# A change to a kernel

A Trainium2 kernel in raw Bass. Each change is traced through the code before it is run; then its result is given, and at the end why.

## The inputs

From the reference program:

~~~python
kernel_name = 'mk_gnn_resnorm_d4_gnn_r64_a272b0'
~~~

The reference program's inputs, by name, type and shape:

~~~text
x: float32 [100000, 48]
src: int32 [50000]
dst: int32 [50000]
edge_attr_48: float32 [50000, 48]
edge_type_8: int32 [50000]
edge_weight: float32 [50000]
edge_weight1: float32 [50000, 1]
L0_gnn_eps: float32 [1]
L2_gnn_weight1: float32 [8, 48, 48]
L2_gnn_weight2: float32 [8, 48, 48]
L2_gnn_bias1: float32 [48]
L2_gnn_bias2: float32 [48]
L3_gnn_theta_w: float32 [48, 48]
L3_gnn_theta_b: float32 [48]
L3_gnn_phi_w: float32 [48, 48]
L3_gnn_phi_b: float32 [48]
~~~

## The kernel

This version passes the check below. Parts that the changes do not touch are left out, as marked.

~~~python
import concourse.bass as bass
from concourse import mybir
from contextlib import ExitStack
F32, I32, F16, BF16 = mybir.dt.float32, mybir.dt.int32, mybir.dt.float16, mybir.dt.bfloat16
ALU, ACT, AX = mybir.AluOpType, mybir.ActivationFunctionType, mybir.AxisListType
N, E, F, R = 100000, 50000, 48, 8
P, T = 128, 4
GE = P * T
U = 4
LU = (4, 4, 2)
NG = -(-E // (GE * U)) * U
NT = NG // U
# ... lines 13 to 15 left out
XW = F + 1
HP = 125
LINE = N // HP
HALF = LINE // 2
# ... lines 20 to 25 left out
RS = 64
XL = RS + F
RK = XL + R + 1
# ... lines 29 to 34 left out
TW, PW, MW = 4 * F + 1, 2 * F + 1, 2 * F + 3
# ... lines 36 to 40 left out
def wait(eng, sem, value):
    if not isinstance(value, int) or value > 0:
        eng.wait_ge(sem, value)
# ... lines 44 to 71 left out
def mid(ap, rows):
    return ap.unsqueeze(2).to_broadcast([ap.shape[0], rows, F])
def gnn(nc, a, out):
    ctx = ExitStack()
    with ctx:
        def sb(name, shape, dt=F32):
            return ctx.enter_context(nc.sbuf_tensor(name, shape, dt))
        def pair(name, shape, dt=F32):
            return [sb(f"{name}{b}", shape, dt) for b in range(2)]
        def sem(name):
            return ctx.enter_context(nc.semaphore(name))
# ... lines 83 to 107 left out
        ident = sb("ident", [P, P])
        bias1 = sb("bias1", [P, RC])
        bias2 = sb("bias2", [P, F])
        bias2c = sb("bias2c", [P, F])
        w1 = sb("w1", [RK, R * F])
        w2 = sb("w2", [P, RC, XL])
        theta = sb("theta", [F, F])
        phi = sb("phi", [F, F])
# ... lines 116 to 122 stand in the diff
        bm = sb("bm", [P, 1])
        lneps = sb("lneps", [P, 1])
        eps100 = sb("eps100", [P, 1])
        zrow = sb("zrow", [1, TW])
        less = sb("less", [1, 1])
        iota1 = sb("iota1", [P, GE])
        far = sb("far", [P, T])
        src = sb("src", [P, NC], I32)
        outf = sb("outf", [P, NC])
        real = sb("real", [P, NC])
        w9 = sb("w9", [P, NC])
        fixed3 = sb("fixed3", [P, K3, NG * T * 5], BF16)
        iota_h = sb("iota_h", [P, GE], F16)
        count = [sb(f"count{k}", [1, 1], I32) for k in range(3)]
        def col(ap, g):
            return ap[:, bass.ds(g * T, T)]
        def rows(table, g, base=0):
# ... lines 140 to 147 left out
        def slots(name, shape, dt=F32, n=U, scope=ctx):
            return [scope.enter_context(nc.sbuf_tensor(f"{name}{s}", shape, dt)) for s in range(n)]
# ... lines 150 to 153 left out
        bank = [ctx.enter_context(nc.psum_tensor(f"bank{b}", [P, GE], F32)) for b in range(8)]
        def wide(ps, w, n=T):
            return ps[:, 0:n * w].rearrange("p (t w) -> p t w", w=w)
        def slot(ap, t):
            return ap.rearrange("f (p t) -> f p t", t=T)[:, :, t]
# ... lines 159 to 173 left out
            def part(work, i, s, k, end=None):
                if (end is not None and k <= end) or (end is None and not begun(i, s, k)):
                    return
                work(*back(i, s, k))
# ... lines 178 to 182 left out
        turns, turns_of, back, begun, part, drained = loops(U)
        def flat(rows_sb):
            return rows_sb[:, :, :].rearrange("p t f -> p (t f)")
# ... lines 186 to 191 stand in the diff
                last = nc.tensor.transpose(dst_ps[:, t, 0:w], slot(cols_sb[0:w, :], t), ident[0:w, 0:w])
            return last
        def gather(s, table, dst, width, col0=0):
# ... lines 195 to 221 left out
        def fr(name, shape, dt=F32):
            return front.enter_context(nc.sbuf_tensor(name, shape, dt))
# ... lines 224 to 226 left out
        def fr(name, shape, dt=F32):
            return counting.enter_context(nc.sbuf_tensor(name, shape, dt))
# ... lines 229 to 233 left out
        with ExitStack() as scope:
            def sc(name, shape, dt=F32):
                return scope.enter_context(nc.sbuf_tensor(name, shape, dt))
            dr, dp, dn, kind = (sc(n, [NG, GE], I32) for n in ("dr", "dp", "dn", "kind"))
            at_i, one_i, steps_i = sc("at_i", [NG, GE], I32), sc("one_i", [P, GE], I32), sc("steps_i", [P, LINE], I32)
            dst, nxt, kind_c, ei, whole_i = (sc(n, [P, NC], I32) for n in ("dst", "nxt", "kind_c", "ei", "whole_i"))
            norm_c, t1, over = (sc(n, [P, NC]) for n in ("norm_c", "t1", "over"))
            same, keepr, penr = (sc(n, [NG, GE]) for n in ("same", "keepr", "penr"))
            hot = [sc(f"hot{r}", [NG, GE]) for r in range(R)]
            firsts = [sc(f"firsts{b}", [1, 256]) for b in range(2)]
            carry = sc("carry", [NG, 1])
            line_first = [dram(f"line_first{b}", (NG,)) for b in range(2)]
            s_kind, s_hot, s_w1, s_pm, s_const, s_col, s_chain, s_ei, s_keep, s_rows, s_ends, s_first, s_carry = (
                sem(n) for n in ("s_kind", "s_hot", "s_w1", "s_pm", "s_const", "s_col", "s_chain", "s_ei", "s_keep",
                                 "s_rows", "s_ends", "s_first", "s_carry"))
            consts = [(ident, "ident"), (bias1, "bias1"), (theta, "thetaT"), (phi, "phiT"), (above, "above")]
            wide_consts = [(bias2, "bias2"), (eps0, "eps")]
            cols = [(dst, "dst"), (src, "src"), (nxt, "nxt"), (w9, "ew"), (kind_c, "kind"), (norm_c, "norm")]
            shifts = [1 << k for k in range(9)]
            with nc.Block() as block:
                @block.sync
                def _(sp):
                    for t, n in cols:
# ... lines 257 to 261 left out
                    for t, n in consts:
                        sp.dma_start(t[:], a[n]).then_inc(s_const, 16)
                    sp.wait_ge(s_w1, 1)
                    sp.dma_start(w1[0:F, :], a["w1"]).then_inc(s_const, 16)
                    sp.dma_start(w1[XL:RK, :], a["apart"]).then_inc(s_const, 16)
# ... lines 267 to 275 stand in the diff
                    sp.wait_ge(s_ends, 1)
                    sp.dma_start(line_first[0].rearrange("(g e) -> g e", e=1), ends[1][:, 0:1]).then_inc(s_first, 16)
                    sp.wait_ge(s_first, 16)
                    sp.dma_start(firsts[0][0:1, 0:NG], line_first[0].rearrange("(o g) -> o g", o=1)).then_inc(s_first, 16)
# ... lines 280 to 284 left out
                    sp.dma_start(edge_keep[0:1, :].rearrange("o (g e) -> (o g) e", e=GE), keepr[:, :]).then_inc(s_rows, 16)
                    sp.dma_start(edge_keep[1:2, :].rearrange("o (g e) -> (o g) e", e=GE), penr[:, :]).then_inc(s_rows, 16)
                    sp.wait_ge(s_hot, 1)
                    for r in range(R):
                        sp.dma_start(onehot[r:r + 1, :].rearrange("o (g e) -> (o g) e", e=GE), hot[r][:, :]).then_inc(s_rows, 16)
# ... lines 290 to 296 stand in the diff
                @block.gpsimd
                def _(pool):
                    nc.gpsimd.iota(at_i[:, :], pattern=[[1, GE]], base=1, channel_multiplier=GE).then_inc(s_ei, 1)
                    nc.gpsimd.iota(steps_i[:, :], pattern=[[1, LINE]], base=0, channel_multiplier=0).then_inc(s_ei, 1)
                    nc.gpsimd.iota(ei[:, :], pattern=[[GE, NG + 2], [1, T]], base=1, channel_multiplier=T).then_inc(s_ei, 1)
                    nc.gpsimd.iota(one_i[:, :], pattern=[[1, GE]], base=1, channel_multiplier=0).then_inc(s_ei, 1)
                @block.vector
                def _(dve):
# ... lines 305 to 311 stand in the diff
                    nc.vector.memset(zrow[:, :], 0.0)
                    nc.vector.memset(less[:, :], -1.0)
                    nc.vector.memset(far[:, :], FAR)
# ... lines 315 to 361 left out
                    nc.vector.tensor_copy(fv[:, :, 4], kind_c[:, :])
                    dc.then(nc.vector.tensor_tensor(t1[:, :], dst[:, :], nxt[:, :], ALU.is_equal))
                    dc.then(nc.vector.tensor_scalar(t1[:, :], t1[:, :], FAR, None, ALU.mult))
# ... lines 365 to 371 stand in the diff
                    dc.then(nc.vector.tensor_scalar(bias2c[:, :], bias2[:, :], 0.0, None, ALU.max))
                    dc.then(nc.vector.tensor_reduce(bm[:, :], bias2c[:, :], AX.X, ALU.add))
                    dc.then(nc.vector.tensor_scalar(bm[:, :], bm[:, :], 1.0 / F, None, ALU.mult))
                    dc.then(nc.vector.tensor_scalar(bias2c[:, :], bias2c[:, :], bm[:, :], None, ALU.subtract))
                    nc.vector.tensor_tensor(thi[0:F, :], theta[:, :], ident[0:F, 0:F], ALU.add)
# ... lines 377 to 387 left out
        with Scope(nc) as scope:
            def sc(name, shape, dt=F32):
                return scope.enter_context(nc.sbuf_tensor(name, shape, dt))
            zeros = sc("zeros", [P, ZW])
            flat_lists = lists.rearrange("k l -> (k l)").rearrange("(q l) -> q l", l=LZ)
            hot_no = [sc(f"hot_no{b}", [P, T, P], F16) for b in range(2)]
            hot_at = [sc(f"hot_at{b}", [P, T, LINE], F16) for b in range(2)]
            marks = [sc(f"marks{b}", [P, T]) for b in range(2)]
            run_end_c = sc("run_end_c", [P, NG * T])
            upto, ones = sc("upto", [HP, LINE]), sc("ones", [HP, HALF])
            below_line = sc("below_line", [HP, 1])
            psC = [bank[b][0:HP, 0:HALF] for b in range(2)]
            psO = bank[2][0:HP, 0:1]
            rest, line_pos, high_pos = sc("rest", [P, NG * T * 5]), sc("line_pos", [HP, LINE]), sc("high_pos", [HP, LINE], BF16)
# ... lines 402 to 405 left out
            with nc.Block() as block:
# ... lines 407 to 427 left out
                def _(act):
                    def mark(i, b):
                        g = i * 2 + b
                        wait(act, s_hots, g - 1)
                        nc.scalar.copy(marks[b][:, :], col(line_at, g)).then_inc(s_mark, 1)
# ... lines 433 to 439 left out
                    nc.scalar.copy(fixed[:, 0:NG * T * 5].rearrange("p (c w) -> p c w", w=5)[:, :, 0], run_end_c[:, :]).then_inc(s_fixed, 1)
# ... lines 441 to 460 left out
                def _(dve):
                    fin, term = Chain(dve, s_fin, 4).turn(0), Chain(dve, s_term, 4).turn(0)
                    nc.vector.memset(zeros[:, :], 0.0).then_inc(s_zeros, 1)
                    fin.then(nc.vector.memset(ones[:, :], 1.0))
                    def compare(i, b):
                        g = i * 2 + b
                        wait(dve, s_count, g - 1)
                        nc.vector.tensor_tensor(hot_no[b][:, :, :], steps_h[:, 0:P].unsqueeze(1).to_broadcast([P, T, P]), col(line_no, g).unsqueeze(2).to_broadcast([P, T, P]), ALU.is_equal)
# ... lines 469 to 486 left out
                    nc.vector.tensor_tensor_scan(upto[:, 0:HALF], ones[:, :], psC[0], 0.0, ALU.mult, ALU.add).then_inc(s_upto, 1)
                    dve.wait_ge(s_upto, 1)
                    nc.vector.tensor_tensor_scan(upto[:, HALF:LINE], ones[:, :], psC[1], upto[:, HALF - 1:HALF], ALU.mult, ALU.add).then_inc(s_upto, 1)
# ... lines 490 to 503 left out
        with Scope(nc) as scope:
            def sc(name, shape, dt=F32):
                return scope.enter_context(nc.sbuf_tensor(name, shape, dt))
# ... lines 507 to 523 left out
            with nc.Block() as block:
# ... lines 525 to 543 left out
                def _(act):
# ... lines 545 to 557 left out
                    def keep_x(i, s):
                        act.wait_ge(s_nx[s], 32 * i + 32)
                        wait(act, s_tw[s], 32 * i)
                        nc.scalar.copy(wt[s][:, :, 0:F], nx[s][:, :, :]).then_inc(s_xc, 1)
                    def ends_of(i, s):
                        nc.scalar.copy(wt[s][:, :, NW - 2:NW], node_pos[:, bass.ds((i * U + s) * ROWS, ROWS), :]).then_inc(s_pc, 1)
# ... lines 564 to 580 left out
                def _(dve):
# ... lines 582 to 621 left out
                    def second_rows(i, s):
# ... lines 623 to 630 left out
                        nc.vector.tensor_tensor(nd[b][:, :, :], wt[s][:, :, F:2 * F], bias2c[0:HP, :].unsqueeze(1).to_broadcast([HP, ROWS, F]), ALU.add).then_inc(s_c2, 1)
# ... lines 632 to 641 left out
        with Scope(nc) as scope:
# ... lines 643 to 652 left out
            wl, em, eu, er, es, place = (
                scope.enter_context(nc.sbuf_tensor(n, [P, T], F32)) for n in ("wl", "em", "eu", "er", "es", "place"))
            psT, psR, psC = bank[0:2], [wide(z, MW) for z in bank[2:4]], bank[4:6]
# ... lines 656 to 664 left out
            with nc.Block() as block:
                @block.sync
                def _(sp):
                    for s in range(U):
                        sp.dma_start(kb[s][PW:MW, :], a["keep_tail"]).then_inc(s_kt, 16)
                    def load(i, s):
# ... lines 671 to 674 left out
                        sp.dma_start(kb[s][0:2 * F, :], edge_keep[0:1, bass.ds(g * GE, GE)].to_broadcast([2 * F, GE])).then_inc(s_kb[s], 16)
# ... lines 676 to 699 left out
                def _(act):
                    def stage(i, s):
                        g = i * U + s
                        wait(act, s_g[s], i * 16 * T)
                        nc.scalar.copy(ib[s][:, 0:T], col(src, g)).then_inc(s_stage, 1)
# ... lines 705 to 707 left out
                    def record(i, s):
# ... lines 709 to 714 left out
                        nc.scalar.copy(rec[s][:, :, :, 1:6], fixed3[:, :, bass.ds(g * T * 5, T * 5)].rearrange("p k (t w) -> p k t w", w=5)).then_inc(s_rec, 1)
                        act.dma_start(cells(lone_rows, g, 0, 0, PW), gb[s][:, :, F:F + PW]).then_inc(s_lsw[s], 16)
                    def from_rows(i, s):
# ... lines 718 to 720 left out
                        nc.scalar.copy(cr[b][:, :, :], psR[b][:, :, PW - 1:MW]).then_inc(s_cr, 1)
                        wait(act, s_tbw[b], 32 * (i * 2 + s // 2))
                        nc.scalar.copy(tb[b][:, :, F:2 * F], psR[b][:, :, F:2 * F]).then_inc(s_cr, 1)
                    def unpack(i, s):
# ... lines 725 to 727 left out
                        nc.scalar.copy(packed[b][:, :], psC[b][0:6, :]).then_inc(s_packed, 1)
                    def relued(i, s):
# ... lines 730 to 733 left out
                        wait(act, s_cols, g - 1)
                        nc.scalar.activation(act0[b][:, :, 0:F], msg[b][:, :, :], ACT.Relu)
                        nc.scalar.copy(act0[b][:, :, 2 * F:MW], fl[s][:, :].unsqueeze(2).to_broadcast([P, T, 3])).then_inc(s_relu, 1)
# ... lines 737 to 760 left out
                def _(pe):
# ... lines 762 to 768 left out
                    def columns(i, s):
# ... lines 770 to 774 left out
                        to_columns(psT[b], act0[b], MW).then_inc(s_cols, 1)
                    def sums(i, s):
# ... lines 777 to 781 left out
                        to_rows(psR[b], scan[b], MW).then_inc(s_rows, 1)
# ... lines 783 to 788 left out
                def _(dve):
# ... lines 790 to 793 left out
                    def run_end(i, s):
                        g = i * U + s
                        epi.turn(g)
                        dve.wait_ge(s_rows, g + 1)
                        nc.vector.scalar_tensor_tensor(out=ey[:, :, :], in0=dst_rows(g), scalar=c[:, :], in1=psR[s % 2][:, :, 0:F], op0=ALU.mult, op1=ALU.add).then_inc(s_sum, 1)
# ... lines 799 to 814 left out
                    def body(i, s):
# ... lines 816 to 826 left out
                        wait(dve, s_cols, g - 1)
# ... lines 828 to 831 left out
                        dve.wait_ge(s_cols, g + 1)
                        dve.wait_ge(s_kb[s], (i + 1) * 32)
                        dve.wait_ge(s_kt, 16 * U)
                        wait(dve, s_rows, g - 1)
# ... lines 836 to 846 left out
        def preparation(k, scope):
            def lt(name):
                return scope.enter_context(nc.sbuf_tensor(f"{name}{k}", [NG, GE], F32))
            tiles = [lt(f"line_{n}") for n in ("now", "before", "after", "keep", "pen", "kind")]
            hot = [lt(f"line_hot{r}_") for r in range(R)] if k == 0 else []
            ones = [scope.enter_context(nc.sbuf_tensor(f"{n}{k}", [1, 1], F32)) for n in ("total", "extra")]
            marks = [scope.sem(f"p{k}_{n}") for n in ("in", "total", "out", "cnt", "keep", "end", "hot")]
            return tiles, hot, ones, marks
# ... lines 855 to 903 left out
        with Scope(nc) as scope:
            def st(name, w, n=2):
                return slots(name, [P, T, w], n=n, scope=scope)
            def sets(names, shape, k):
                return [scope.enter_context(nc.sbuf_tensor(f"{n}{k}_", shape, F32)) for n in names]
            xa, ls, rt = st("xa", PW, U), st("lsb", XL, U), st("rt", 2 * F, U)
            x2d, x3d, xo = st("x2d", F, U), st("x3d", F, U), st("xob", F, U)
            ob = slots("ob", [P, T], I32, scope=scope)
            own_row = slots("own_row", [P, T], scope=scope)
            xT = slots("bxT", [RK, GE], scope=scope)
            nb, kp = slots("nb", [F, GE], scope=scope), slots("kp", [XL, GE], scope=scope)
            hm = [slots(f"hm{b}", [P, GE], n=RC, scope=scope) for b in range(2)]
            mw, sc, dT = (slots(n, [w, GE], n=2, scope=scope) for n, w in (("mw", F), ("sc", XL), ("dT", RS)))
            big = {k: sets(("by", "bd", "bq"), [P, T, F], k) for k in (2, 3, 4)}
            few = {k: sets(("bm", "bu", "br", "bs"), [P, T], k) for k in (2, 3, 4)}
            psT, psH, psM, psR, psD = bank[0], bank[2:5], bank[5], wide(bank[6], P), bank[7]
            psTh = wide(bank[7], F)
            s_xa, s_ls, s_oh, s_nb, s_kb, s_kp, s_x2w, s_x3w, s_rtw = (
                [scope.sem(f"b_{n}{s}") for s in range(U)] for n in (
                    "xa", "ls", "oh", "nb", "kb", "kp", "x2w", "x3w", "rtw"))
            s_o = [sem(f"b_o{s}") for s in range(U)]
            parent_no, parent = slots("parent_no", [P, T], scope=scope), st("parent", PW, U)
# ... lines 926 to 934 stand in the diff
            first_list = preparation(0, scope)
            s_cen, s_sq, s_var, s_std, s_ln = ({k: scope.sem(f"b_{n}{k}") for k in (2, 3, 4)} for n in ("cen", "sq", "var", "std", "ln"))
            with nc.Block() as block:
                @block.sync
                def _(sp):
                    sp.wait_ge(s_ones, 1)
                    def load(i, s):
# ... lines 942 to 944 left out
                        wait(sp, s_cols, g - U + 1)
                        sp.dma_start(ls[s][:, :, 0:F], cells(lone_rows, g, 0, 0, F)).then_inc(s_ls[s], 16)
                        sp.dma_start(ls[s][:, :, RS:XL], cells(lone_rows, g, 0, F, 2 * F)).then_inc(s_ls[s], 16)
                        wait(sp, s_m, g - U + 1)
                        sp.sem_inc(sp_turn, 1)
                        sp.dma_start(xT[s][XL:RK, :], onehot[:, bass.ds(g * GE, GE)]).then_inc(s_oh[s], 16)
                        wait(sp, s_mw, g - U + 1)
                        sp.dma_start(nb[s][:, :], a["norm_row"][bass.ds(g * GE, GE)].partition_broadcast(F)).then_inc(s_nb[s], 16)
                        wait(sp, s_scan2, g - U + 1)
                        sp.dma_start(kb[s][0:F, :], edge_keep[0:1, bass.ds(g * GE, GE)].to_broadcast([F, GE])).then_inc(s_kb[s], 16)
                        wait(sp, s_scan3, g - U + 1)
                        sp.dma_start(kp[s][RS:XL, :], edge_keep[1:2, bass.ds(g * GE, GE)].to_broadcast([F, GE])).then_inc(s_kp[s], 16)
                    def store_x2(i, s):
                        g = i * U + s
                        sp.wait_ge(s_x2, g + 1)
                        sp.dma_start(rows(layer[2], g, OFF + 1), flat(x2d[s])).then_inc(s_x2w[s], 16)
# ... lines 961 to 966 stand in the diff
                        sp.wait_ge(s_x3, g + 1)
                        sp.dma_start(rows(layer[3], g, OFF + 1), flat(x3d[s])).then_inc(s_x3w[s], 16)
                    def load_numbers(i, s):
# ... lines 970 to 973 left out
                    def store_parents(i, s):
# ... lines 975 to 977 left out
                        sp.dma_start(rows(parent_rows, g), flat(parent[s])).then_inc(s_pw[s], 16)
# ... lines 979 to 991 left out
                    for s in range(U):
                        for done in (s_x2w, s_rtw, s_x3w, s_pw):
                            sp.wait_ge(done[s], 16 * NT)
                @block.scalar
                def _(act):
# ... lines 997 to 1004 left out
                    def copy_x(i, s):
                        g = i * U + s
                        act.wait_ge(s_cols, g + 1)
                        wait(act, s_m, g - U + 1)
                        nc.scalar.copy(xT[s][0:XL, :], psT[0:XL, :]).then_inc(s_xT, 1)
                    def copy_d(i, s):
                        g, b = i * U + s, s % 2
                        act.wait_ge(s_d, g + 1)
                        wait(act, s_th, g - 1)
                        nc.scalar.copy(dT[b][0:F, :], psD[0:F, :]).then_inc(s_dT, 1)
                    def hidden(i, s):
                        g, b = i * U + s, s % 2
                        wait(act, s_m, g - 1)
                        for q in range(RC):
                            act.wait_ge(s_h, RC * g + q + 1)
                            nc.scalar.activation(hm[b][q][:, :], psH[q][:, :], ACT.Relu, bias=bias1[:, q:q + 1]).then_inc(s_h1, 1)
                    def copy_rows(i, s):
                        g = i * U + s
# ... lines 1023 to 1029 stand in the diff
                        nc.scalar.copy(ib[s][:, 0:T], parent_no[s][:, :]).then_inc(s_pi, 1)
                    def body(i, s, end=None):
                        part(copy_x, i, s, 0, end)
                        part(number, i, s, 1, end)
# ... lines 1034 to 1043 left out
                    act.wait_ge(s_ones, 1)
# ... lines 1045 to 1070 left out
                def _(pe):
                    def columns(i, s):
                        g = i * U + s
                        pe.wait_ge(s_ls[s], (i + 1) * 32)
                        wait(pe, s_xT, g)
                        pe.sem_inc(pe_turn, 1)
                        to_columns(psT, ls[s], XL).then_inc(s_cols, 1)
                    def second(i, s):
                        g, b = i * U + s, s % 2
                        pe.wait_ge(s_h1, RC * (g + 1))
                        wait(pe, s_mw, g)
                        wait(pe, s_scan3, g)
                        pe.sem_inc(pe_turn, 1)
                        nc.tensor.matmul(psM[0:XL, :], pmt[:, :], xT[s][:, :], start=True, stop=False)
                        for q in range(RC):
                            last = nc.tensor.matmul(psM[0:XL, :], w2[:, q, :], hm[b][q][:, :], start=False, stop=q == RC - 1)
                        last.then_inc(s_m, 1)
                    def cols_d(i, s):
                        g = i * U + s
# ... lines 1090 to 1096 stand in the diff
                        pe.wait_ge(s_oh[s], (i + 1) * 16)
                        pe.sem_inc(pe_turn, 1)
                        for q in range(RC):
                            wait(pe, s_h1, RC * (g - 1) + q + 1)
                            nc.tensor.matmul(psH[q][:, :], w1[:, q * P:(q + 1) * P], xT[s][:, :], start=True, stop=True).then_inc(s_h, 1)
                    def own(i, s):
                        g, b = i * U + s, s % 2
# ... lines 1104 to 1120 stand in the diff
                        part(cols_d, i, s, 3, end)
                        part(first, i, s, 0, end)
                        part(own, i, s, 3, end)
                        part(sums, i, s, 1, end)
                    pe.wait_ge(s_ones, 1)
                    drained(pe, body, 3)
                @block.vector
                def _(dve):
                    ln = {k: Chain(dve, s_ln[k], n) for k, n in ((2, 3), (3, 3), (4, 2))}
                    nc.vector.memset(zeros[:, :], 0.0)
                    for z in ls:
                        nc.vector.memset(z[:, :, F:RS], 0.0)
                    for b in range(2):
                        nc.vector.memset(sc[b][32:RS, :], 1.0)
                        last = nc.vector.memset(dT[b][32:RS, :], 1.0)
                    last.then_inc(s_ones, 1)
                    prepare_lines(dve, 0, first_list)
                    dve.wait_ge(s_ones, 1)
# ... lines 1139 to 1164 left out
                    def weigh(i, s):
                        g, b = i * U + s, s % 2
                        dve.wait_ge(s_m, g + 1)
                        dve.wait_ge(s_nb[s], (i + 1) * 16)
                        nc.vector.tensor_tensor(mw[b][:, :], psM[0:F, :], nb[s][:, :], ALU.mult).then_inc(s_mw, 1)
                    def add_up(i, s):
                        g, b = i * U + s, s % 2
                        dve.wait_ge(s_mw, g + 1)
                        dve.wait_ge(s_kb[s], (i + 1) * 16)
                        wait(dve, s_rows, g - 1)
                        wait(dve, s_scan2, g)
                        start = 0.0 if not begun(i, s, 1) else sc[1 - b][0:F, GE - 1:GE]
                        nc.vector.tensor_tensor_scan(sc[b][0:F, :], kb[s][0:F, :], mw[b][:, :], start, ALU.mult, ALU.add).then_inc(s_scan2, 1)
                    def highest(i, s):
                        g, b = i * U + s, s % 2
                        dve.wait_ge(s_m, g + 1)
                        dve.wait_ge(s_kp[s], (i + 1) * 16)
                        wait(dve, s_rows, g - 1)
# ... lines 1183 to 1192 stand in the diff
                    def norm3_end(i, s):
                        g = i * U + s
                        wait(dve, s_x3w[s], 16 * i)
                        wait(dve, s_d, g - U + 1)
                        scaled(3, i, s, x3d[s][:, :, :]).then_inc(s_x3, 1)
                    def norm4(i, s):
                        g = i * U + s
                        ln[4].turn(g)
                        dve.wait_ge(s_th, g + 1)
                        nc.vector.tensor_tensor(big[4][0][:, :, :], psTh[:, :, :], rt[s][:, :, F:2 * F], ALU.add).then_inc(s_y4, 1)
# ... lines 1203 to 1210 left out
                    def body(i, s, end=None):
                        part(norm2, i, s, 0, end)
                        part(weigh, i, s, 1, end)
                        part(add_up, i, s, 1, end)
# ... lines 1215 to 1222 stand in the diff
                        part(norm4_end, i, s, 3, end)
                    drained(dve, body, 3)
        idxb, idx3, oi2 = (sb(n, [P, NC], I32) for n in ("idxb", "idx3", "oi2"))
        w_2 = sb("w_2", [P, NC])
# ... lines 1227 to 1241 left out
        def level(k, table):
# ... lines 1243 to 1248 left out
            with Scope(nc) as scope:
# ... lines 1250 to 1267 left out
                psT, psR, psC = bank[0:2], [wide(z, wm) for z in bank[2:4]], bank[4:6]
# ... lines 1269 to 1271 left out
                (s_stage, s_msg, s_cols, s_scan, s_rows, s_cr, s_rec, s_hot, s_pack, s_packed, s_lw, s_lt, s_y0, s_ds, s_pl) = (se(n) for n in ("stage", "msg", "cols", "scan", "rows", "cr", "rec", "hot", "pack", "packed", "lw",
                                          "lt", "y0", "ds", "pl"))
                with nc.Block() as block:
                    @block.sync
                    def _(sp):
                        n = turns_of(sp, k)
                        def load(i, s):
# ... lines 1279 to 1282 left out
                            if k == 0:
                                sp.sem_inc(sp_turn, 1)
                                sp.dma_start(flat(gp[s]), rows(parent_rows, g)).then_inc(s_gp[s], 16)
                        def load_keep(i, s):
# ... lines 1287 to 1289 left out
                            sp.dma_start(kb[s][0:2 * F, :], list_keep[k][0:1, bass.ds(g * GE, GE)].to_broadcast([2 * F, GE])).then_inc(s_kb[s], 16)
                            if k < 2:
                                sp.dma_start(kb[s][2 * F:PW, :], list_keep[k][0:1, bass.ds(g * GE, GE)]).then_inc(s_kb[s], 16)
                        def store(i, s):
                            g, b = i * U + s, s % 2
                            if k == 0:
# ... lines 1296 to 1298 left out
                                sp.dma_start(rows(first_sum, g), flat(y0[b])).then_inc(s_yw[b], 16)
# ... lines 1300 to 1332 left out
                    def _(act):
                        n = turns_of(act, k)
                        def stage(i, s):
                            act.wait_ge(s_lc[s], 16 * i + 16)
                            wait(act, s_g[s], i * 16 * gathers)
                            nc.scalar.copy(ib[s][:, 0:T], lc[s][:, 1 if k == 0 else 0, :]).then_inc(s_stage, 1)
                        def record(i, s):
# ... lines 1340 to 1343 left out
                            if k < 2:
                                wait(act, s_pack, g - U + 1)
                                if k == 1:
                                    wait(act, s_o[s], i * 16 * T)
                                    nc.scalar.copy(ob[s][:, :], lc[s][:, 3, :])
                                nc.scalar.copy(rec[s][:, :, 0], gp[s][:, :, 2 * F])
                                nc.scalar.copy(rec[s][:, :, 1], gr[s][:, :, 2 * F] if k == 0 else lc[s][:, 1, :])
                                nc.scalar.copy(rec[s][:, :, 2], lc[s][:, 2, :]).then_inc(s_rec, 1)
                            else:
                                nc.scalar.copy(col(idx3, g), gp[s][:, :, 2 * F])
                                nc.scalar.copy(col(oi2, g), lc[s][:, 3, :])
                                nc.scalar.copy(col(w_2, g), lc[s][:, 2, :]).then_inc(s_rec, 1)
                        def from_rows(i, s):
                            g, b = i * U + s, s % 2
                            act.wait_ge(s_rows, g + 1)
                            if k < 2:
                                wait(act, s_hot, g - 1)
                                nc.scalar.copy(cr[b][:, :, :], psR[b][:, :, PW - 1:MW]).then_inc(s_cr, 1)
                            else:
                                nc.scalar.copy(block_of(fourth, g), psR[b][:, :, F:2 * F]).then_inc(s_cr, 1)
# ... lines 1364 to 1367 left out
                            nc.scalar.copy(lt[b][:, :, 0:2 * F], psR[b][:, :, 0:2 * F]).then_inc(s_cr, 1)
                        def unpack(i, s):
# ... lines 1370 to 1372 left out
                            nc.scalar.copy(packed[b][:, :], psC[b][0:3, :]).then_inc(s_packed, 1)
# ... lines 1374 to 1417 left out
                    def _(pe):
                        n = turns_of(pe, k)
                        def columns(i, s):
# ... lines 1421 to 1424 left out
                            to_columns(psT[b], msg[b], wm).then_inc(s_cols, 1)
# ... lines 1426 to 1432 left out
                        def sums(i, s):
# ... lines 1434 to 1437 left out
                            to_rows(psR[b], scan[b], wm).then_inc(s_rows, 1)
# ... lines 1439 to 1445 left out
                    def _(dve):
                        n = turns_of(dve, k)
                        def message(i, s):
# ... lines 1449 to 1452 left out
                            wait(dve, s_cols, g - 1)
# ... lines 1454 to 1463 left out
                            nc.vector.tensor_tensor(msg[b][:, :, 0:2 * F], gp[s][:, :, 0:2 * F], lc[s][:, 2, :].unsqueeze(2).to_broadcast([P, T, 2 * F]), ALU.mult).then_inc(s_msg, 1)
# ... lines 1465 to 1485 left out
                        def add_up(i, s):
                            g, b = i * U + s, s % 2
                            dve.wait_ge(s_cols, g + 1)
                            dve.wait_ge(s_kb[s], (i + 1) * (32 if k < 2 else 16))
                            wait(dve, s_rows, g - 1)
# ... lines 1491 to 1507 left out
        def steps(runs):
            U = LU[2]
            turns, turns_of, back, begun, part, drained = loops(U)
            with Scope(nc) as scope:
# ... lines 1512 to 1521 left out
                s_stage, s_msg, s_cols, s_scan, s_rows, s_rb, s_acc, s_obs = (
                    se(n) for n in ("stage", "msg", "cols", "scan", "rows", "rb", "acc", "obs"))
                psT, psR = bank[0:2], [wide(z, F) for z in bank[2:4]]
                with nc.Block() as block:
                    @block.sync
                    def _(sp):
                        n = turns_of(sp, 2)
                        m = n * U
                        def one(k, source, target, mode):
                            def load(i, s):
                                wait(sp, s_scan, k * m + i * U + s - U + 1)
                                sp.dma_start(kb[s][0:F, :], list_keep[2][0:1, bass.ds((i * U + s) * GE, GE)].to_broadcast([F, GE])).then_inc(s_kb[s], 16)
                            def store(i, s):
                                g, b = i * U + s, s % 2
                                if target is not None:
                                    sp.wait_ge(s_rb, k * m + g + 1)
                                    sp.dma_start(rows(target, g, 1), flat(rbuf[b])).then_inc(s_rst[b], 16)
# ... lines 1539 to 1548 left out
                    def _(act):
                        n = turns_of(act, 2)
                        m = n * U
                        def one(k, source, target, mode):
                            def stage(i, s):
                                wait(act, s_g[s], (k * n + i) * 16 * T)
                                nc.scalar.copy(ib[s][:, 0:T], col(idx3, i * U + s)).then_inc(s_stage, 1)
                            def number(i, s):
                                nc.scalar.copy(ob[s][:, :], col(oi2, i * U + s)).then_inc(s_obs, 1)
                            def unload(i, s):
                                g, b = i * U + s, s % 2
                                act.wait_ge(s_rows, k * m + g + 1)
# ... lines 1561 to 1563 left out
                                nc.scalar.copy(rbuf[b][:, :, :], psR[b][:, :, :]).then_inc(s_rb, 1)
# ... lines 1565 to 1610 left out
                    def _(pe):
                        n = turns_of(pe, 2)
                        m = n * U
                        def one(k, source, target, mode):
                            def body(i, s):
# ... lines 1616 to 1620 left out
                                to_columns(psT[b], msg[b]).then_inc(s_cols, 1)
                                pe.wait_ge(s_scan, at_g + 1)
                                wait(pe, s_acc, at_g - 1)
                                wait(pe, s_rb, at_g - 1)
                                pe.sem_inc(pe_turn, 1)
                                to_rows(psR[b], scan[b]).then_inc(s_rows, 1)
# ... lines 1627 to 1629 left out
                    def _(dve):
                        n = turns_of(dve, 2)
                        m = n * U
                        def one(k, source, target, mode):
                            def epilogue(i, s):
                                g, b = i * U + s, s % 2
                                mine = block_of(total_2, g)
                                if mode == "first":
                                    dve.wait_ge(s_rows, k * m + g + 1)
                                    wait(dve, s_rst[b], (k * n + i) * (16 * (U // 2)) + s // 2 * 16)
                                    nc.vector.tensor_tensor(rbuf[b][:, :, :], psR[b][:, :, :], block_of(fourth, g), ALU.add).then_inc(s_rb, 1)
                                    nc.vector.tensor_tensor(mine, mine, psR[b][:, :, :], ALU.add).then_inc(s_acc, 1)
                                    return
                                dve.wait_ge(s_rb, k * m + g + 1)
# ... lines 1644 to 1648 left out
                            def message(i, s):
# ... lines 1650 to 1652 left out
                                wait(dve, s_cols, at_g - 1)
                                nc.vector.tensor_tensor(msg[b][:, :, :], gb[s][:, :, :], mid(col(w_2, g), T), ALU.mult).then_inc(s_msg, 1)
                            def add_up(i, s):
                                g, b = i * U + s, s % 2
                                at_g = k * m + g
                                dve.wait_ge(s_cols, at_g + 1)
                                dve.wait_ge(s_kb[s], (k * n + i + 1) * 16)
                                wait(dve, s_rows, at_g - 1)
# ... lines 1661 to 1689 left out
        def norm_tiles(scope, tag, b):
            return ([scope.enter_context(nc.sbuf_tensor(f"{tag}{n}{b}", [P, T, F], F32)) for n in ("y", "d", "q")],
                    [scope.enter_context(nc.sbuf_tensor(f"{tag}{n}{b}", [P, T], F32)) for n in ("m", "u", "r", "s")])
        with Scope(nc) as scope:
# ... lines 1694 to 1698 left out
                scope.sem(f"m_{n}") for n in ("add", "sum", "cen", "sq", "var", "std", "xd", "ln"))
            with nc.Block() as block:
                @block.sync
                def _(sp):
                    n = turns_of(sp, 0)
                    def load(i, s):
                        g = i * U + s
                        wait(sp, s_sum, g - U + 1)
                        sp.dma_start(flat(yb[s]), rows(first_sum, g)).then_inc(s_in[s], 16)
# ... lines 1708 to 1767 left out
        with Scope(nc) as scope:
            gb = slots("cgb", [P, T, F], scope=scope)
            sg = slots("csg", [P, T, F], scope=scope)
            xT = slots("xT", [XL + R, GE], scope=scope)
            hm = [slots(f"chm{b}", [P, GE], n=RC, scope=scope) for b in range(2)]
            mw = slots("cmw", [F, GE], n=2, scope=scope)
            nb = slots("cnb", [F, GE], scope=scope)
            big, few = norm_tiles(scope, "cn", 0)
            psT, psR, psH, psM = bank[0:2], [wide(z, F) for z in bank[2:4]], bank[4:7], bank[7]
# ... lines 1777 to 1923 left out
        with Scope(nc) as scope:
            gb, sg = (slots(n, [P, T, F], scope=scope) for n in ("dgb", "dsg"))
            lc = slots("doc", [P, T], scope=scope)
            dT, xT = slots("ddT", [RS, GE], n=2, scope=scope), slots("xT3", [F, GE], n=2, scope=scope)
# ... lines 1928 to 1930 left out
            psT, psR, psM, psD = bank[0:2], [wide(z, F) for z in bank[2:4]], bank[4], bank[5][0:F, :]
            psTh = [wide(z, F) for z in bank[6:8]]
# ... lines 1933 to 2124 left out
~~~

## The check

Each version is built for the chip and then run in the instruction-level simulator with its race detector on. The run must end, and the outputs must be finite and agree with the reference within bounds. A version can fail by a data race, a semaphore race, a deadlock, NaN or inf, wrong values, a read of memory that it has not written, or a refusal by the build. The simulator fills memory that was never written with NaN and refuses most reads of bytes that still belong to an earlier tile.

## Change 1, to the kernel above

~~~diff
--- before.py
+++ after.py
@@ -116,7 +116,6 @@
         pm = sb("pm", [F, F])
         pmt = sb("pmt", [RK, XL])
         thi = sb("thi", [F + 2, F])
-        back2 = sb("back2", [XL, XL])
         eps0 = sb("eps0", [P, 1])
         c = sb("c", [P, 1])
         c2 = sb("c2", [P, 1])
@@ -186,6 +185,10 @@
         def to_columns(dst_ps, rows_sb, w=F, c0=0):
             for t in range(T):
                 last = nc.tensor.transpose(slot(dst_ps[0:w, :], t), rows_sb[:, t, c0:c0 + w], ident[:, :])
+            return last
+        def to_blocks(dst_ps, rows_sb, w=F):
+            for t in range(T):
+                last = nc.tensor.transpose(dst_ps[0:w, t * P:(t + 1) * P], rows_sb[:, t, 0:w], ident[:, :])
             return last
         def to_rows(dst_ps, cols_sb, w=F):
             for t in range(T):
@@ -267,9 +270,6 @@
                     sp.dma_start(w2[:, :, 0:F], a["w2"]).then_inc(s_const, 16)
                     sp.dma_start(thi[F:F + 1, :], a["theta_b"].partition_broadcast(1)).then_inc(s_const, 16)
                     sp.dma_start(thi[F + 1:F + 2, :], a["phi_b"].partition_broadcast(1)).then_inc(s_const, 16)
-                    sp.dma_start(back2[0:F, 0:F], a["ident"][0:F, 0:F]).then_inc(s_const, 16)
-                    sp.dma_start(back2[F:XW, 0:F], a["bias2"].partition_broadcast(1)).then_inc(s_const, 16)
-                    sp.dma_start(back2[RS:XL, RS:XL], a["ident"][0:F, 0:F]).then_inc(s_const, 16)
                     sp.dma_start(pmt[RK - 1:RK, RS:XL], a["below"]).then_inc(s_const, 16)
                     for t, n in wide_consts:
                         sp.dma_start(t[:, :], a[n].partition_broadcast(P)).then_inc(s_const, 16)
@@ -290,7 +290,7 @@
                     sp.wait_ge(s_pm, 1)
                     sp.dma_start(pmt[RS:XL, RS:XL], pm[:, :]).then_inc(s_pm, 16)
                     sp.wait_ge(s_rows, 16 * (2 + R))
-                    sp.wait_ge(s_const, 16 * (len(consts) + len(wide_consts) + 9))
+                    sp.wait_ge(s_const, 16 * (len(consts) + len(wide_consts) + 6))
                     sp.wait_ge(s_pm, 17)
                     sp.wait_ge(s_first, 32)
                     sp.wait_ge(s_carry, 32)
@@ -305,7 +305,6 @@
                     dc = Chain(dve, s_chain, 38).turn(0)
                     nc.vector.memset(w1[:, :], 0.0)
                     nc.vector.memset(w2[:, :, :], 0.0)
-                    nc.vector.memset(back2[:, :], 0.0)
                     nc.vector.memset(pmt[:, :], 0.0).then_inc(s_w1, 1)
                     nc.vector.memset(lneps[:, :], LN_EPS)
                     nc.vector.memset(eps100[:, :], 100 * LN_EPS)
@@ -365,7 +364,7 @@
                     nc.vector.tensor_tensor(outf[:, :], t1[:, :], dst[:, :], ALU.add)
                     dc.then(nc.vector.tensor_tensor(keepr[:, :], dr[:, :], dp[:, :], ALU.is_equal))
                     nc.vector.tensor_scalar(penr[:, :], keepr[:, :], 1.0, LOW, ALU.subtract, ALU.mult).then_inc(s_keep, 1)
-                    dve.wait_ge(s_const, 16 * (len(consts) + len(wide_consts) + 9))
+                    dve.wait_ge(s_const, 16 * (len(consts) + len(wide_consts) + 6))
                     dc.then(nc.vector.tensor_scalar(c[:, :], eps0[:, :], 2.0, None, ALU.add))
                     dc.then(nc.vector.tensor_tensor(c2[:, :], c[:, :], c[:, :], ALU.mult))
                     dc.then(nc.vector.tensor_scalar(c2[:, :], c2[:, :], 1.0 / F, None, ALU.mult))
@@ -926,9 +925,9 @@
             s_pg = [sem(f"b_pg{s}") for s in range(U)]
             s_pn, s_pw = ([scope.sem(f"b_{n}{s}") for s in range(U)] for n in ("pn", "pw"))
             s_pi = scope.sem("b_pi")
-            (s_ones, s_cols, s_xT, s_h, s_h1, s_m, s_mw, s_scan2, s_scan3, s_rows, s_rc, s_d, s_dT, s_th,
+            (s_ones, s_cols, s_xT, s_h, s_h1, s_m, s_mw, s_scan2, s_scan3, s_rows, s_rc, s_rb, s_d, s_dT, s_th,
              s_x2, s_x3, s_xo, s_y4, s_own) = (scope.sem(f"b_{n}") for n in (
-                 "ones", "cols", "xT", "h", "h1", "m", "mw", "scan2", "scan3", "rows", "rc", "d", "dT", "th",
+                 "ones", "cols", "xT", "h", "h1", "m", "mw", "scan2", "scan3", "rows", "rc", "rb", "d", "dT", "th",
                  "x2", "x3", "xo", "y4", "own"))
             zeros = scope.enter_context(nc.sbuf_tensor("bzeros", [P, FILL], F32))
             s_fill = scope.sem("b_fill")
@@ -961,6 +960,7 @@
                     def store_rt(i, s):
                         g = i * U + s
                         sp.wait_ge(s_rc, g + 1)
+                        sp.wait_ge(s_rb, g + 1)
                         sp.dma_start(cells(run_rows, g, 1, PW, TW), rt[s][:, :, :]).then_inc(s_rtw[s], 16)
                     def store_x3(i, s):
                         g = i * U + s
@@ -1023,7 +1023,7 @@
                         act.wait_ge(s_rows, g + 1)
                         wait(act, s_y4, g - U + 1)
                         wait(act, s_rtw[s], 16 * i)
-                        nc.scalar.copy(rt[s][:, :, :].rearrange("p t (k f) -> p t k f", f=F), psR.rearrange("p t (k w) -> p t k w", w=RS)[:, :, :, 0:F]).then_inc(s_rc, 1)
+                        nc.scalar.copy(rt[s][:, :, F:2 * F], psR[:, :, RS:XL]).then_inc(s_rc, 1)
                     def number(i, s):
                         act.wait_ge(s_pn[s], (i + 1) * 16)
                         wait(act, s_pg[s], i * 16 * T)
@@ -1090,7 +1090,7 @@
                         pe.wait_ge(s_x3, g + 1)
                         wait(pe, s_y4, g)
                         pe.sem_inc(pe_turn, 1)
-                        to_columns(psD, x3d[s]).then_inc(s_d, 1)
+                        to_blocks(psD, x3d[s]).then_inc(s_d, 1)
                     def first(i, s):
                         g = i * U + s
                         pe.wait_ge(s_xT, g + 1)
@@ -1104,17 +1104,16 @@
                         pe.wait_ge(s_dT, g + 1)
                         pe.sem_inc(pe_turn, 1)
                         for t in range(T):
-                            last = nc.tensor.matmul(psTh[:, t, :], slot(dT[b][0:F + 2, :], t), thi[:, :], start=True, stop=True)
+                            last = nc.tensor.matmul(psTh[:, t, :], dT[b][0:F + 2, t * P:(t + 1) * P], thi[:, :], start=True, stop=True)
                         last.then_inc(s_th, 1)
                     def sums(i, s):
                         g, b = i * U + s, s % 2
                         pe.wait_ge(s_scan2, g + 1)
                         pe.wait_ge(s_scan3, g + 1)
                         wait(pe, s_rc, g)
+                        wait(pe, s_rb, g)
                         pe.sem_inc(pe_turn, 1)
-                        for t in range(T):
-                            last = nc.tensor.matmul(psR[:, t, 0:XL], slot(sc[b], t), back2[:, :], start=True, stop=True)
-                        last.then_inc(s_rows, 1)
+                        to_rows(psR, sc[b], XL).then_inc(s_rows, 1)
                     def body(i, s, end=None):
                         part(columns, i, s, 0, end)
                         part(second, i, s, 1, end)
@@ -1183,10 +1182,15 @@
                         wait(dve, s_scan3, g)
                         start = 0.0 if not begun(i, s, 1) else sc[1 - b][RS:XL, GE - 1:GE]
                         nc.vector.tensor_tensor_scan(sc[b][RS:XL, :], kp[s][RS:XL, :], psM[RS:XL, :], start, ALU.add, ALU.max).then_inc(s_scan3, 1)
+                    def add_bias(i, s):
+                        g = i * U + s
+                        dve.wait_ge(s_rows, g + 1)
+                        wait(dve, s_rtw[s], 16 * i)
+                        nc.vector.tensor_tensor(rt[s][:, :, 0:F], psR[:, :, 0:F], bias2[:, :].unsqueeze(1).to_broadcast([P, T, F]), ALU.add).then_inc(s_rb, 1)
                     def norm3(i, s):
                         g = i * U + s
                         ln[3].turn(g)
-                        dve.wait_ge(s_rc, g + 1)
+                        dve.wait_ge(s_rb, g + 1)
                         dve.wait_ge(s_x2, g + 1)
                         ln[3].then(nc.vector.scalar_tensor_tensor(out=big[3][0][:, :, :], in0=rt[s][:, :, 0:F], scalar=0.0, in1=x2d[s][:, :, :], op0=ALU.max, op1=ALU.add))
                         center(3)
@@ -1215,8 +1219,9 @@
                         part(lambda *at: spread_of(2, *at), i, s, 0, end)
                         part(highest, i, s, 1, end)
                         part(norm2_end, i, s, 0, end)
+                        part(norm4, i, s, 3, end)
+                        part(add_bias, i, s, 1, end)
                         part(norm3, i, s, 2, end)
-                        part(norm4, i, s, 3, end)
                         part(lambda *at: spread_of(3, *at), i, s, 2, end)
                         part(lambda *at: spread_of(4, *at), i, s, 3, end)
                         part(norm3_end, i, s, 2, end)
~~~

### Trace

1. Hunks in order.
 - `back2` [XL, XL] is removed from SBUF.
 - `to_blocks` is added: it transposes T row groups into contiguous column blocks `t * P:(t + 1) * P`.
 - Three `back2` DMAs on `s_const` go. The two waits change from `+ 9` to `+ 6`.
 - The `back2` memset goes.
 - Semaphore `s_rb` ("rb") is added to the tuple.
 - `store_rt` also waits `s_rb`.
 - `copy_rows` on Scalar now copies only `psR[:, :, RS:XL]` into `rt[s][:, :, F:2F]`.
 - `cols_d` uses `to_blocks` into `psD` (bank 7), and `own` reads `dT` by blocks.
 - `sums` waits `s_rb` and uses `to_rows(psR, sc[b], XL)` into bank 6.
 - Vector gets `add_bias`, and `norm3` waits `s_rb` instead of `s_rc`.
 - In the Vector body, `norm4` moves ahead and `add_bias` is inserted at depth 1.

2. Constant count. The one-off `s_const` DMAs printed before were w1[0:F], w1[XL:RK], w2, two `thi` rows, three `back2` and pmt's last row, which makes 9. After removal there are 6. Both waits become 16*(5+2+6) = 208, equal to the total of all increments. The removed memset carried no increment; the `pmt` memset keeps `s_w1`. No dc-chain member is dropped, so the 38 stands. Closed.

3. Values of `sums`. XL = 64+48 = 112. Before, column f < 48 was sc row f plus bias2[f] times row F (=1.0 from `memset(sc[b][32:RS, :], 1.0)`). Columns 64..111 were rows 64..111. Now `to_rows` writes psR[:, t, 0:112] as the plain transpose of `slot(sc[b][0:112], t)` with ident[0:112, 0:112]. The bias moves to `add_bias`. Rows 48..63 hold 1.0, so all 112 rows are finite. Per t the output starts at column 128t and the last ends at 384+112 = 496, below 512. The slot mapping is the same as before. The values agree.

4. Operands of `add_bias`. in0 is psR (PSUM) [128,4,48], in1 is bias2 (SBUF) broadcast to [128,4,48], and the output is `rt[s][:, :, 0:F]` in SBUF. One PSUM input on Vector is legal by the Trainium skill's PSUM page. bias2 is loaded on all 128 partitions through `wide_consts`, Vector waited for it in the first block, and the printed lines write only bias2c afterwards. Closed.

5. Block layout. `to_blocks(psD, x3d[s])` writes column t*128+p from row p of group t, w = 48. `copy_d` copies [0:48, 0:512] whole. `own` takes dT[0:50, 128t:128t+128] for output t, giving psTh[p, t]. Before, column 4p+t was written and read by `slot`. The pairing is consistent. Rows 48 and 49 are 1.0 from the `dT` memset of 32:RS. Does anything else read dT or psD by slot? The printed lines show no such reader.

6. Reuse of psR. For g=0, `wait(pe, s_rc, 0)` and `wait(pe, s_rb, 0)` are skipped. At g=1, rc>=1 and rb>=1 mean both readers of g=0 are done. At g=5 both must reach 5. The last turn is alike. Both bank readers are covered before the next write.

7. Bank 6 read by two engines. After `s_rows >= g+1`, Scalar reads columns 64..111 and Vector reads 0..47 of the same bank and partitions, with nothing between them. The Trainium skill's PSUM page says even read against read collides on silicon. Does the check flag it? The edge phase has the same shape in printed lines. Vector's `run_end` waits `s_rows, g + 1` and reads `psR[s % 2][:, :, 0:F]`, while Scalar's `from_rows` reads `psR[b][:, :, PW - 1:MW]` under waits partly left out. That version passes the check, which suggests read pairs are not reported, though hidden waits might separate those two. This stays a residual risk.

8. Reuse of rt. For columns 0:F, `add_bias` at g=4 (i=1, s=0) waits `s_rtw[0] >= 16`, so the first store is done. norm3(0) is an earlier Vector instruction, and its `ln[3].then` waits for its read to complete. The store waits both rc and rb, so it sees both halves. norm3 reads after `s_rb >= g+1`. For columns F:2F, `copy_rows` keeps its waits on y4 and rtw.

9. norm4 reads `rt[s][:, :, F:2F]`, written by Scalar. Vector formerly saw `s_rc` through norm3, and that wait has gone. Is the read still ordered? norm4(g) waits `s_th >= g+1` from own(g), in PE turn g+3. In turn g+2, sums(g+1) waited `s_rc >= g+1`, so for g=0..N-2 the copy precedes. For g=N-1 there is no sums(N). There own(N-1) waits `s_dT >= N`, from copy_d(N-1). copy_d(N-1) depends on x3(N-1), three turns deep, while copy_rows(N-1) is a stage-1 result. The Scalar queue is strict FIFO by the Trainium skill's PSUM page, so if copy_rows is issued earlier, its write precedes the `s_dT` increment. The Scalar body's placement of copy_rows is left out. The depth of `sums` makes stage 1 natural, and a placement later than depth 3 is not suggested anywhere. It closes on that footing.

10. Deadlock. Vector turn j now waits, in order, for own(j-3) through norm4 and then sums(j-1) through add_bias. PE turn j runs columns(j), second(j-1), cols_d(j-3), first(j), own(j-3), sums(j-1).
 - cols_d needs x3(j-3), from Vector turn j-1.
 - It also needs y4 of j-4, from turn j-1.
 - sums needs scan2 and scan3 of j-1, which add_up and highest give before norm4 in the same turn, and rb of j-2 from turn j-1.
 - first needs copy_x(j), which needs m of j-4.
 - copy_rows(j-1) needs y4 of j-5.
 In turn 1, norm4 and norm3 do not run; sums(0) follows scans of 0, and add_bias passes. In a middle turn 10, own(7) needs copy_d(7), which needs x3(7) from turn 9. In the drain the same order holds without the younger parts.
 The one open edge is Scalar. If its depth-2 square root for norm3 stood before copy_d, Vector's norm4 would wait behind it, while that root needs a variance issued later. Those Scalar lines are left out and not in the diff, so the printed lines show no cycle.

11. `s_rb` takes the place after `s_rc` in both the tuple and the names. It has one incrementing engine and monotone waits from PE, SP and Vector. SBUF shrinks.

12. Forecast. No certain fault is found. The riskiest new access is the Vector read of psR beside Scalar's, and its reuse is closed by `wait(pe, s_rb, g)`. The moved norm4 read is covered by `s_th`. What remains is the concurrent bank read and the unseen Scalar order. A pass is expected.

Verdict before the run: it passes the check (chance of passing: 80 in 100).

### Result

The version failed with a data race.

~~~text
PsumBankConflict: PSUM bank conflict (core 0): Activation READ(bank6) and the earlier DVE READ(bank6) both use PSUM bank 6, partitions 0-31, and nothing orders them: the earlier instruction is DVE instruction #3435 and engine Activation is only synchronized with DVE instructions through #3432.
Prior Instruction I-7243 : DVE TensorTensor wait:S[b_rows]>=1 out=[dt.float32@rt0_set:[[384, 128], [96, 4], [1, 48]]] in=[dt.float32@bank6_set:[[512, 128], [128, 4], [1, 48]], dt.float32@bias2_set:[[48, 128], [0, 4], [1, 48]]] op=AluOpType.add  update:S[b_rb]++1
Current Instruction I-5861 : ACT TensorCopy wait:S[b_rows]>=1 out=[dt.float32@rt0_set+48:[[384, 128], [96, 4], [1, 48]]] in=[dt.float32@bank6_set+64:[[512, 128], [128, 4], [1, 48]]]  update:S[b_rc]++1
~~~

## Trying a fix

Step 7 names this fault. Vector `add_bias` (I-7243) and Scalar `copy_rows` (I-5861) wait only for `s_rows` and read bank 6, columns 0:F and RS:XL. Each engine needs its own bank; a wait between them could close a cycle through the left-out Scalar order.

~~~diff
--- before.py
+++ after.py
@@ -917,5 +917,5 @@
             few = {k: sets(("bm", "bu", "br", "bs"), [P, T], k) for k in (2, 3, 4)}
             psT, psH, psM, psR, psD = bank[0], bank[2:5], bank[5], wide(bank[6], P), bank[7]
-            psTh = wide(bank[7], F)
+            psTh, psB = wide(bank[7], F), wide(bank[1], F)
             s_xa, s_ls, s_oh, s_nb, s_kb, s_kp, s_x2w, s_x3w, s_rtw = (
                 [scope.sem(f"b_{n}{s}") for s in range(U)] for n in (
@@ -1114,4 +1114,5 @@
                         wait(pe, s_rb, g)
                         pe.sem_inc(pe_turn, 1)
+                        to_rows(psB, sc[b])
                         to_rows(psR, sc[b], XL).then_inc(s_rows, 1)
                     def body(i, s, end=None):
@@ -1187,5 +1188,5 @@
                         dve.wait_ge(s_rows, g + 1)
                         wait(dve, s_rtw[s], 16 * i)
-                        nc.vector.tensor_tensor(rt[s][:, :, 0:F], psR[:, :, 0:F], bias2[:, :].unsqueeze(1).to_broadcast([P, T, F]), ALU.add).then_inc(s_rb, 1)
+                        nc.vector.tensor_tensor(rt[s][:, :, 0:F], psB[:, :, :], bias2[:, :].unsqueeze(1).to_broadcast([P, T, F]), ALU.add).then_inc(s_rb, 1)
                     def norm3(i, s):
                         g = i * U + s
~~~

Vector now reads bank 1 and Scalar bank 6. The last transpose signals `s_rows` after both sets, and `sums` already waits for `s_rc` and `s_rb` before either bank is rewritten. No wait is added, so no cycle can form from this patch. The printed PE code uses no other part of bank 1 here. The remaining risks are a left-out use of bank 1 and the final `norm4` read of `rt`, which likely rests on Scalar order; both look small. Chance of passing: 87 in 100.

The patched version passed the check.

The run confirms that separate banks remove the conflict and that no deadlock follows; the patched version was not run on a chip. The patch cures the fault, keeps both reads free to overlap, and costs bank 1 and four more transposes per trip. "wait only for `s_rows`" is false: both also wait for `s_rtw[s]`, and `copy_rows` for `s_y4`. "needs its own bank" is too strong, and the feared cycle guesses at left-out Scalar lines.

## Why change 1 failed

The deciding rule is on the Trainium skill's PSUM page: it reports `PSUM_COLLISION` for ScalarE-read with VectorE-read on one bank and quadrant, disjoint columns included, mostly with wrong data. Before the change only `copy_rows` read the bank; `norm3` waited for `s_rc` and read `rt` and `x2d`. A chip would be harmed where the two reads overlap; this kernel was not run on one.

The trace in hindsight. Step 7 found the exact pair and the rule, then set them aside: "which suggests read pairs are not reported". That inference rested on `run_end` and `from_rows`, whose ordering the step itself called partly unseen, so the pair proved nothing about the checker. Against it stood a measured rule on the skill page and two printed waits on the same `s_rows` value with no edge between the reads.

Step 12 is right that `wait(pe, s_rb, g)` closes the reuse of `psR`, and it lists the concurrent bank read as remaining. Its error is to find no certain fault and expect a pass with that read open. The wait, like all of step 6, orders PE's next write after the reads, not one read after the other.

Step 9 calls `x3(N-1)` "three turns deep"; `part(norm3_end, i, s, 2, end)` puts it at depth 2. The step also closed the last trip on an assumed place of `copy_rows` in Scalar's body. The patched version keeps that order of `norm4` and raised no error there. The count of 208 in step 2, the column bound of 496 in step 3 and the block layout in step 5 hold up.

To carry over. When a change lets a second engine, even a reader, access one PSUM bank in the same 32-partition quadrant, look for a chain of waits, direct or through other instructions, that orders the two accesses; another bank or quadrant also removes the conflict. A shared wait on the producer, disjoint columns, or a guard on the next PE write does not provide it.
